# Expert slot count reduced from 256 to 192, with the hidden activations repacked so the 64-slot tail's high and low parts share one stationary tile

A Trainium2 kernel in raw Bass, reviewed for correctness before it was run.

## The reference

~~~python
import numpy as np
import jax
import jax.numpy as jnp
def _softmax(x, axis=-1):
    return jax.nn.softmax(x, axis=axis)
def _gelu(x):
    return jax.nn.gelu(x, approximate=True)
def _silu(x):
    return jax.nn.silu(x)
def _sigmoid(x):
    return jax.nn.sigmoid(x)
def _layernorm(x, axis=-1, eps=1e-05):
    m = jnp.mean(x, axis=axis, keepdims=True)
    v = jnp.var(x, axis=axis, keepdims=True)
    return (x - m) / jnp.sqrt(v + eps)
def _scatter_add(tgt, idx, src, axis=0):
    return tgt.at[idx].add(src)
def _segment_sum(src, seg, n):
    return jax.ops.segment_sum(src, seg, n)
kernel_name = 'mk_perceiver_d1_seqx_r2_ca53b5'
def setup_inputs(seed: int=0):
    np.random.seed(seed)
    _w = jnp.asarray
    def _rec_inputs():
        import jax
        import jax.numpy as jnp
        _rk = jax.random.key(seed)
        x = 7.22e-05 + 1 * jax.random.normal(jax.random.fold_in(_rk, 1), (8, 64, 512), jnp.float32)
        _lenS = 64 - jax.random.randint(jax.random.fold_in(_rk, 7), (8,), 0, max(1, 64 // 4) + 1, jnp.int32)
        _lenS2 = 1601 - jax.random.randint(jax.random.fold_in(_rk, 8), (8,), 0, max(1, 1601 // 4) + 1, jnp.int32)
        _ctx_1024P = jax.random.normal(jax.random.fold_in(_rk, 11), (8, 16, 512), jnp.float32)
        _ctx_1024c = jax.random.dirichlet(jax.random.fold_in(_rk, 511), 0.3 * jnp.ones((16,), jnp.float32), (8, 1601))
        _ctx_1024t = jnp.einsum('bsk,bkd->bsd', _ctx_1024c, _ctx_1024P)
        _ctx_1024t = _ctx_1024t * jax.lax.rsqrt(jnp.mean(jnp.square(_ctx_1024t)) + 1e-12) * 0.953939
        ctx_1024 = 4.13588e-05 + 0.999923 * (_ctx_1024t + 0.3 * jax.random.normal(jax.random.fold_in(_rk, 611), (8, 1601, 512), jnp.float32))
        _validS = jnp.arange(64)[None, :] < _lenS[:, None]
        _validS2 = jnp.arange(1601)[None, :] < _lenS2[:, None]
        _causal = jnp.tril(jnp.ones((64, 64), dtype=bool))
        mask_BxS2_ik0 = jnp.where(jnp.broadcast_to(_validS2[:, :], (8, 1601)), 0, 1).astype(jnp.int32)
        return (x, ctx_1024, mask_BxS2_ik0)
    x, ctx_1024, mask_BxS2_ik0 = _rec_inputs()
    def _L0_xattn_setup():
        import jax, jax.numpy as jnp
        import numpy as np
        B, LQ, LK, D = (4, 1024, 1024, 512)
        H = 16
        HD = D // H
        def _split_heads(x):
            b, l, _ = x.shape
            return x.reshape(b, l, H, HD).transpose(0, 2, 1, 3)
        key = jax.random.key(seed)
        ks = jax.random.split(key, 10)
        s = 0.02
        return {'hidden_states': jax.random.normal(ks[0], (B, LQ, D), jnp.float32), 'context': jax.random.normal(ks[1], (B, LK, D), jnp.float32), 'attention_mask': jax.random.randint(ks[2], (B, LK), 0, 2, jnp.int32), 'q_w': jax.random.normal(ks[3], (D, D), jnp.float32) * s, 'q_b': jnp.zeros((D,), jnp.float32), 'k_w': jax.random.normal(ks[4], (D, D), jnp.float32) * s, 'k_b': jnp.zeros((D,), jnp.float32), 'v_w': jax.random.normal(ks[5], (D, D), jnp.float32) * s, 'v_b': jnp.zeros((D,), jnp.float32)}
    _L0_xattn_all = _L0_xattn_setup()
    _L0_xattn_in = {k: v for k, v in _L0_xattn_all.items() if k in ('q_w', 'q_b', 'k_w', 'k_b', 'v_w', 'v_b')}
    del _L0_xattn_all
    def _L0_attn_setup():
        import jax, jax.numpy as jnp
        import numpy as np
        import math
        HIDDEN = 512
        NUM_LAYERS = 24
        INIT_RANGE = 0.02
        key = jax.random.key(seed)
        k1, k2 = jax.random.split(key)
        B, S, H = (4, 2048, HIDDEN)
        hidden_states = jax.random.normal(k1, (B, S, H), dtype=jnp.float32)
        std = INIT_RANGE / math.sqrt(2.0 * NUM_LAYERS * H)
        W_q = jax.random.normal(k2, (H, H), dtype=jnp.float32) * std
        return {'hidden_states': hidden_states, 'W_q': W_q}
    _L0_attn_all = _L0_attn_setup()
    _L0_attn_in = {k: v for k, v in _L0_attn_all.items() if k in ('W_q',)}
    del _L0_attn_all
    def _L0_ffn_setup():
        import jax, jax.numpy as jnp
        import numpy as np
        D_MODEL = 512
        D_FF = 2048
        NUM_EXPERTS = 8
        TOP_K = 2
        B, S = (4, 512)
        key = jax.random.key(seed)
        ks = jax.random.split(key, 8)
        scale_in = 1.0 / np.sqrt(D_MODEL)
        scale_ff = 1.0 / np.sqrt(D_FF)
        return {'x': jax.random.normal(ks[0], (B, S, D_MODEL), dtype=jnp.float32), 'gate_w': jax.random.normal(ks[1], (D_MODEL, NUM_EXPERTS), dtype=jnp.float32) * scale_in, 'gate_b': jnp.zeros((NUM_EXPERTS,), dtype=jnp.float32), 'w1': jax.random.normal(ks[2], (NUM_EXPERTS, D_MODEL, D_FF), dtype=jnp.float32) * scale_in, 'b1': jnp.zeros((NUM_EXPERTS, D_FF), dtype=jnp.float32), 'w2': jax.random.normal(ks[3], (NUM_EXPERTS, D_FF, D_MODEL), dtype=jnp.float32) * scale_ff, 'b2': jnp.zeros((NUM_EXPERTS, D_MODEL), dtype=jnp.float32)}
    _L0_ffn_all = _L0_ffn_setup()
    _L0_ffn_in = {k: v for k, v in _L0_ffn_all.items() if k in ('gate_w', 'gate_b', 'w1', 'b1', 'w2', 'b2')}
    del _L0_ffn_all
    return {'x': x, 'ctx_1024': ctx_1024, 'mask_BxS2_ik0': mask_BxS2_ik0, 'L0_xattn_q_w': _L0_xattn_in['q_w'], 'L0_xattn_q_b': _L0_xattn_in['q_b'], 'L0_xattn_k_w': _L0_xattn_in['k_w'], 'L0_xattn_k_b': _L0_xattn_in['k_b'], 'L0_xattn_v_w': _L0_xattn_in['v_w'], 'L0_xattn_v_b': _L0_xattn_in['v_b'], 'L0_attn_W_q': _L0_attn_in['W_q'], 'L0_ffn_gate_w': _L0_ffn_in['gate_w'], 'L0_ffn_gate_b': _L0_ffn_in['gate_b'], 'L0_ffn_w1': _L0_ffn_in['w1'], 'L0_ffn_b1': _L0_ffn_in['b1'], 'L0_ffn_w2': _L0_ffn_in['w2'], 'L0_ffn_b2': _L0_ffn_in['b2']}
def reference(x, ctx_1024, mask_BxS2_ik0, L0_xattn_q_w, L0_xattn_q_b, L0_xattn_k_w, L0_xattn_k_b, L0_xattn_v_w, L0_xattn_v_b, L0_attn_W_q, L0_ffn_gate_w, L0_ffn_gate_b, L0_ffn_w1, L0_ffn_b1, L0_ffn_w2, L0_ffn_b2):
    import jax
    import jax.numpy as jnp
    def _L0_xattn_ref(hidden_states, context, attention_mask, q_w, q_b, k_w, k_b, v_w, v_b):
        import jax, jax.numpy as jnp
        import numpy as np
        B, LQ, LK, D = (4, 1024, 1024, 512)
        H = 16
        HD = D // H
        def _split_heads(x):
            b, l, _ = x.shape
            return x.reshape(b, l, H, HD).transpose(0, 2, 1, 3)
        q = _split_heads(hidden_states @ q_w.T + q_b)
        k = _split_heads(context @ k_w.T + k_b)
        v = _split_heads(context @ v_w.T + v_b)
        scores = jnp.einsum('bhqd,bhkd->bhqk', q, k) / jnp.sqrt(jnp.float32(HD))
        mask = (attention_mask > 0)[:, None, None, :]
        scores = jnp.where(mask, -jnp.inf, scores)
        probs = jax.nn.softmax(scores, axis=-1)
        ctx = jnp.einsum('bhqk,bhkd->bhqd', probs, v)
        ctx = ctx.transpose(0, 2, 1, 3).reshape(ctx.shape[0], ctx.shape[2], H * HD)
        return ctx
    def _L0_attn_ref(hidden_states, W_q):
        import jax, jax.numpy as jnp
        import numpy as np
        import math
        HIDDEN = 512
        NUM_LAYERS = 24
        INIT_RANGE = 0.02
        q = jnp.einsum('bsh,oh->bso', hidden_states, W_q)
        pre_attn = jnp.einsum('bso,bto->bst', q, hidden_states)
        attention = jnp.einsum('bst,bth->bsh', pre_attn, hidden_states)
        return attention
    def _L0_ffn_ref(x, gate_w, gate_b, w1, b1, w2, b2):
        import jax, jax.numpy as jnp
        import numpy as np
        D_MODEL = 512
        D_FF = 2048
        NUM_EXPERTS = 8
        TOP_K = 2
        B, S = (4, 512)
        b, s, d = x.shape
        xf = x.reshape(-1, d)
        T = xf.shape[0]
        logits = xf @ gate_w + gate_b
        top_v, top_i = jax.lax.top_k(logits, TOP_K)
        top_w = jax.nn.softmax(top_v, axis=-1)
        cw = jnp.zeros((T, NUM_EXPERTS), dtype=x.dtype)
        cw = cw.at[jnp.arange(T)[:, None], top_i].add(top_w)
        out = jnp.zeros_like(xf)
        for e in range(NUM_EXPERTS):
            h = jax.nn.relu(xf @ w1[e] + b1[e])
            y = h @ w2[e] + b2[e]
            out = out + cw[:, e:e + 1] * y
        return out.reshape(b, s, d)
    x = x + _L0_xattn_ref(_layernorm(x, axis=-1), ctx_1024, mask_BxS2_ik0, L0_xattn_q_w, L0_xattn_q_b, L0_xattn_k_w, L0_xattn_k_b, L0_xattn_v_w, L0_xattn_v_b)
    x = x + _L0_attn_ref(_layernorm(x, axis=-1), L0_attn_W_q)
    x = x + _L0_ffn_ref(_layernorm(x, axis=-1), L0_ffn_gate_w, L0_ffn_gate_b, L0_ffn_w1, L0_ffn_b1, L0_ffn_w2, L0_ffn_b2)
    return x
_drawn_inputs = setup_inputs
def setup_inputs(seed=0):
    import zlib
    import numpy as np
    out = dict(_drawn_inputs(seed))
    spreads = {'L0_xattn_q_b': (0.0, 0.289),
     'L0_xattn_k_b': (0.0, 0.8),
     'L0_xattn_v_b': (0.0, 0.1),
     'L0_ffn_gate_b': (0.0, 0.1),
     'L0_ffn_b1': (0.0, 0.1),
     'L0_ffn_b2': (0.0, 0.1)}
    factors = {}
    for name, (base, spread) in spreads.items():
        noise = np.random.default_rng([zlib.crc32(name.encode()), seed]).standard_normal(out[name].shape)
        drawn = base * np.exp(spread * noise) if base else spread * noise
        out[name] = jnp.asarray(drawn.astype(out[name].dtype))
    for name, factor in factors.items():
        out[name] = (out[name] * factor).astype(out[name].dtype)
    return out
~~~

## The kernel before

This version passed the check below.

Parts that the change does not touch are left out, as marked.

~~~python
from contextlib import ExitStack
import concourse.bass as bass
from concourse import mybir
ALU = mybir.AluOpType
ACT = mybir.ActivationFunctionType
AX = mybir.AxisListType
F32 = mybir.dt.float32
F32R = mybir.dt.float32r
BF16 = mybir.dt.bfloat16
I32 = mybir.dt.int32
U32 = mybir.dt.uint32
P = 128
BANK = 512
B, S, D = 8, 64, 512
T = B * S
TT = T // P
C = D // P
LK = 1601
HD = 32
HPC = P // HD
KT = -(-LK // P)
KP = KT * P
KC = 402
NKC = 4
LKP = KC * NKC
CC = KP // NKC
E, F = 8, 2048
NP = F // 512
FC = 4
HB = FC // 2
SLOTS = 256
ST = SLOTS // P
BLOCKS = T // SLOTS
SCALE = float(HD) ** -0.5
EPS = 1e-5
LOWEST = -3.0e38
def steps_of(last):
    steps = []
    for h in range(2):
        v = [("v", h, j) for j in range((KT + 1) // 2)]
        k = [] if h and last else [("k", 1 - h, j) for j in range(2 * NKC)]
        s = [[("s", 4 * h + r, j) for j in range(NKC)] for r in range(4)]
        e = [("e", 4 * h + r, 0) for r in range(4)]
        d = [("d", 2 * h, 0)]
        r = [("r", 2 * h, 0), ("r", 2 * h + 1, 0)]
# ... lines 46 to 55 left out
STEPS = [steps_of(False), steps_of(True)]
ITEMS = [[s for s in steps if s[0] in "vskr"] for steps in STEPS]
KV = [[s for s in items if s[0] in "kv"] for items in ITEMS]
NW = len(ITEMS[0])
NKV = len(KV[0])
FIRST_K = 2 * NKC
NPT = 2 * (KT + 1)
PTD = 3
TPH = KT // 2 + 1
FILLED = (["att0", "att1", "att2", "att3", "b1", "turn0_0", "turn0_1", "q0_0", "q0_1", "turn0_2", "turn0_3",
           "pre0", "pre1", "own0", "own1", "q1_0", "q1_1", "turn1_0", "turn1_1", "pre2", "pre3", "own2", "own3",
           "turn1_2", "turn1_3", "logits", "earlier", "total", "places", "weights", "b2_0", "b2_1", "b2_2", "b2_3"])
COPIED = [n for n in FILLED if n[:4] == "turn" or n[0] == "q" or n == "b1"]
# ... lines 69 to 85 left out
RING = [[s for s in items if not spare(s)] for items in ITEMS]
# ... lines 87 to 97 left out
def layer(nc, x, ctxT, mask, qwT, kwT, vwT, wqT, bias3, gate_w, gate_b, w1, b1, w2, b2, out):
    with ExitStack() as top:
        def sem(name):
            return top.enter_context(nc.semaphore(name))
        def sb(stack, name, shape, dt):
            return stack.enter_context(nc.sbuf_tensor(name, shape, dt))
        work = [top.enter_context(nc.psum_tensor(f"work{i}", [P, BANK], F32)) for i in range(4)]
        ptp = [top.enter_context(nc.psum_tensor(f"ptp{i}", [P, BANK], F32)) for i in range(3)]
        pv = top.enter_context(nc.psum_tensor("pv", [P, BANK], F32))
# ... lines 107 to 134 left out
        with ExitStack() as m:
# ... lines 136 to 153 left out
            iota_s = sb(m, "iota_s", [P, SLOTS], F32)
            slot_id = sb(m, "slot_id", [P, BLOCKS, ST], F32)
            ones16 = sb(m, "ones16", [P, P], BF16)
            before = sb(m, "before", [P, P], BF16)
            wts = sb(m, "wts", [P, 4, TT], F32)
            best = sb(m, "best", [P, 2, TT, E], F32)
            chosen = sb(m, "chosen", [P, TT, E], BF16)
            place = sb(m, "place", [P, TT, BLOCKS * E], F32)
            total = sb(m, "total", [P, 4], F32)
            crowded = sb(m, "crowded", [P, 1], I32)
            cw = sb(m, "cw", [P, TT, E], F32)
            cw2 = sb(m, "cw2", [P, TT, E], F32)
            cwT = sb(m, "cwT", [E, T], F32)
            placeT = sb(m, "placeT", [E, T], F32)
            place_e = sb(m, "place_e", [E, T], F32R)
            ones_e = sb(m, "ones_e", [E, P], F32R)
            xn = [sb(m, f"xn_{n}", [P, TT, D], F32R) for n in ("hi", "lo")]
            w1s = [sb(m, f"w1_{n}", [P, 2, C, 512], F32R) for n in ("hi", "lo")]
            hf = sb(m, "hf", [P, FC, SLOTS], F32)
            w2s = [sb(m, f"w2_{n}", [P, 2, FC, D], F32R) for n in ("hi", "lo")]
            with ExitStack() as m2:
                gT = sb(m2, "gT", [P, C, T], F32)
                pre = sb(m2, "pre", [P, TT, P], F32)
            hs = [sb(m, f"h_{n}", [P, 2, FC, SLOTS], F32R) for n in ("hi", "lo")]
            xg = [sb(m, f"xg_{n}", [P, C, SLOTS], F32R) for n in ("hi", "lo")]
            pick = sb(m, "pick", [P, TT, SLOTS], F32R)
            put = sb(m, "put", [P, ST, T], F32R)
        vwraw = pr[:, 1:3, 0:D * C // 2].rearrange("p a (b n) -> p a b n", n=D)
        ld_x, ld_b = sem("x_loaded"), sem("biases_loaded")
        ld_qw, ld_vw = sem("q_weight_loaded"), sem("v_weight_loaded")
        ld_kw = [sem(f"k_weight_half_loaded{h}") for h in range(2)]
        ld_raw = [sem(f"context_chunk_loaded{i}") for i in range(2)]
        ld_mask = sem("mask_loaded")
        consts = sem("constants_ready")
        chain = sem("vector_step")
        ln1 = sem("x_normalised")
# ... lines 190 to 218 left out
        placeT_done, flag_done = sem("places_transposed"), sem("crowded_ready")
        pick_done, xg_full, xg_hi, xg_lo = sem("pick_ready"), sem("gathered"), sem("gathered_hi"), sem("gathered_lo")
        row_done, row_full, put_done = sem("expert_places_ready"), sem("places_broadcast"), sem("put_ready")
        y_hi, y_lo, y_put = sem("output_hi"), sem("output_lo"), sem("output_scattered")
# ... lines 223 to 226 left out
        w1_hi, w1_lo, w2_hi, w2_lo = sem("w1_hi"), sem("w1_lo"), sem("w2_hi"), sem("w2_lo")
        h_full, h_relu, h_hi, h_lo = sem("hidden_full"), sem("hidden_relu"), sem("hidden_hi"), sem("hidden_lo")
        p2_used = sem("w2_piece_used")
        y_out = sem("expert_output_added")
        stored = sem("output_stored")
        LASTB, LASTE = B - 1, E - 1
        yb = ptp + [pv]
        block = top.enter_context(nc.Block())
        def own(eng, sem, value):
            eng.wait_ge(sem, value)
            if not isinstance(value, int):
                eng.nop(nofuse=True)
        def overflow(eng, experts):
            eng.wait_ge(flag_done, 1)
            with eng.If(eng.value_load(crowded[0:1, 0:1], min_val=0, max_val=1) > 0):
                experts(1)
                eng.nop(nofuse=True)
        @block.sync
        def _(sp):
            def load_chunk(b, k, first=False):
                if not first:
                    own(sp, c_lo, NKC * b + k - 1)
                src = ctxT[b:b + 1] if isinstance(b, int) else ctxT[bass.ds(b, 1)]
                sp.dma_start(raw[:, k % 2], src[:, :, k * CC:(k + 1) * CC].rearrange(
                    "o (c p) n -> p (o c) n", p=P)).then_inc(ld_raw[k % 2], 16)
            def load_mask(b):
                src = mask[b:b + 1, :] if isinstance(b, int) else mask[bass.ds(b, 1), :]
                sp.dma_start(pr[:, 0, 0:LK].bitcast(I32), src.broadcast_to([P, LK])).then_inc(ld_mask, 16)
            sp.dma_start(brow[:], bias3).then_inc(ld_b, 16)
            def load_kw(h):
                cols = slice(h * D // 2, (h + 1) * D // 2)
                sp.dma_start(kwraw[:, :, cols], kwT[:, cols].rearrange("(c p) n -> p c n", p=P)).then_inc(ld_kw[h], 16)
            load_kw(0)
            load_chunk(0, 0, True)
            load_chunk(0, 1, True)
            sp.dma_start(xin[:], x.rearrange("(t p) d -> p t d", p=P)).then_inc(ld_x, 16)
            load_chunk(0, 2)
# ... lines 264 to 296 left out
            def expert(ph, e, fresh=False, last=False):
                for p in range(NP):
# ... lines 299 to 302 left out
                    load_w2(ph, e, p, fresh and p < 2)
            def experts(ph):
                load_w1(ph, 0, 0, ph == 0)
                expert(ph, 0, ph == 0)
# ... lines 307 to 315 left out
        def _(pool):
            pool.memset(ident[:], 0.0).then_inc(consts, 1)
            pool.memset(ones[:], 1.0).then_inc(consts, 1)
            pool.wait_ge(consts, 2)
            pool.affine_select(out=ident[:], in_=ident[:], compare_op=ALU.not_equal, fill=1.0, base=0,
                               pattern=[[-1, P]], channel_multiplier=1).then_inc(consts, 1)
            for q in qbd:
                pool.memset(q[:].bitcast(F32), 0.0).then_inc(consts, 1)
            pool.memset(pr[:, :, LKP:KP], 0.0).then_inc(consts, 1)
            pool.wait_ge(consts, 6)
            def ctx_lo(b, k):
                own(pool, c_hi, NKC * b + k + 1)
                sl = slice(k * CC, (k + 1) * CC)
                pool.tensor_tensor(cx[1][:, :, sl], raw[:, k % 2], cx[0][:, :, sl].bitcast(F32),
                                   ALU.subtract).then_inc(c_lo, 1)
            pool.wait_ge(c_lo, 1)
            for k in range(1, NKC):
                ctx_lo(0, k)
            with pool.Fori(1, B) as b:
                for k in range(NKC):
                    ctx_lo(b, k)
            pool.wait_ge(c_lo, NKC * B)
            pool.sem_inc(att_over, 1)
            pool.wait_ge(att_over, 4)
            pool.memset(pre[:], 0.0).then_inc(zeroed, 1)
            pool.iota(iota_e[:], pattern=[[0, TT], [1, E]], base=0, channel_multiplier=0,
                      allow_small_or_imprecise_dtypes=True).then_inc(zeroed, 1)
            pool.iota(iota_s[:], pattern=[[1, SLOTS]], base=1, channel_multiplier=0,
                      allow_small_or_imprecise_dtypes=True).then_inc(zeroed, 1)
            pool.iota(slot_id[:], pattern=[[SLOTS, BLOCKS], [P, ST]], base=1, channel_multiplier=1,
                      allow_small_or_imprecise_dtypes=True).then_inc(zeroed, 1)
            pool.memset(ones16[:], 1.0).then_inc(zeroed, 1)
            pool.wait_ge(zeroed, 5)
            pool.affine_select(out=before[:], in_=ones16[:], compare_op=ALU.is_gt, fill=0.0, base=0,
                               pattern=[[1, P]], channel_multiplier=-1).then_inc(zeroed, 1)
            for t in range(TT):
                pool.wait_ge(x_hi, t + 1)
                pool.tensor_tensor(xn[1][:, t], hn[:, t], xn[0][:, t].bitcast(F32), ALU.subtract).then_inc(x_lo, 1)
            def expert(ph, e, fresh=False):
                n = e + E * ph
                for p in range(NP):
                    if not (fresh and p < 2):
                        own(pool, p2_used, NP * n + p - 1)
                    for f in range(FC):
                        own(pool, h_relu, FC * (NP * n + p) + f + 1)
                        pool.tensor_copy(hs[0][:, p % 2, f], hf[:, f]).then_inc(h_hi, 1)
            def experts(ph):
                expert(ph, 0, ph == 0)
                with pool.Fori(1, E) as e:
                    expert(ph, e)
            experts(0)
            overflow(pool, experts)
        @block.scalar
        def _(act):
            def copy(dst, src, signal):
                act.activation(dst, src, ACT.Copy).then_inc(signal, 1)
            def ctx_hi(b, k):
                act.wait_ge(ld_raw[k % 2], 16 * (2 * b + k // 2 + 1))
                copy(cx[0][:, :, k * CC:(k + 1) * CC], raw[:, k % 2], c_hi)
            def root(o, ts):
                act.wait_ge(var_done, o)
                act.activation(stat[:, 44 + ts[0]:45 + ts[-1]], stat[:, 40 + ts[0]:41 + ts[-1]],
                               ACT.Sqrt).then_inc(root_done, 1)
            def key_hi(h, j, bank):
                k, m = j // 2, j % 2
                act.activation(kk[0][:, m, k * KC:(k + 1) * KC], work[bank][:, 0:KC], ACT.Identity,
                               bias=biasT[:, C + 2 * h + m:C + 2 * h + m + 1]).then_inc(kv_hi, 1)
            def kv_item(b, last, step):
# ... lines 384 to 419 left out
            for c in range(C):
                act.wait_ge(t_full, C + 2 + c)
                act.activation(qT[:, c], yb[c][:], ACT.Identity, bias=biasT[:, c:c + 1]).then_inc(q_done, 1)
            def exponentials(b, r):
                act.wait_ge(nmx_done, 8 * b + r + 1)
# ... lines 425 to 432 left out
            LAST_READ = {(CC * (k + 1) - 1) // (2 * P): k for k in range(NKC)}
# ... lines 434 to 457 left out
            def w1_part(ph, e, p, fresh=False):
                s, n = p % 2, e + E * ph
                act.wait_ge(ld_w1[s], 16 * (2 * n + p // 2 + 1))
                if not fresh:
                    act.wait_ge(h_full, HB * (NP * n + p - 1))
                copy(w1s[0][:, s], w1raw[:, s], w1_hi)
            def w2_part(ph, e, p, fresh=False):
                s, n = p % 2, e + E * ph
                act.wait_ge(ld_w2[s], 16 * (2 * n + p // 2 + 1))
                if not fresh:
                    act.wait_ge(p2_used, NP * n + p - 1)
                copy(w2s[0][:, s], w2raw[:, s], w2_hi)
            def first_weights(p):
# ... lines 471 to 495 left out
            inputs_hi(half(0))
            q_copied(1)
            turned(1, 0)
            turned(1, 1)
            root(5, half(1))
            turned(1, 2)
            turned(1, 3)
            inputs_hi(half(1))
            first_weights(1)
            def gathered(n):
                for i in range(2):
                    act.wait_ge(xg_full, 2 * n + i + 1)
                    copy(xg[0][:, 2 * i:2 * i + 2], work[2 + i][:].rearrange("p (c n) -> p c n", c=2), xg_hi)
            def outputs(n):
                act.wait_ge(p2_used, NP * (n + 1))
                if not (isinstance(n, int) and n == 0):
                    act.wait_ge(y_put, TT * n)
                for i in range(ST):
                    copy(ys[0][:, i], yb[i][:], y_hi)
            def expert(ph, e, fresh=False, first=False, last=False):
                n = e + E * ph
                for p in range(NP):
                    if p == NP - 1 and not last:
                        w1_part(ph, e + 1, 0)
                    if p < NP - 1 and not (fresh and p == 0):
                        w1_part(ph, e, p + 1)
                    if not (fresh and p < 2):
                        w2_part(ph, e, p)
                    for f in range(FC):
                        c = FC * (NP * n + p) + f
                        if f % 2 == 0:
                            act.wait_ge(h_full, HB * (NP * n + p) + f // 2 + 1)
                        if not (fresh and p == 0):
                            act.wait_ge(h_lo, c - 3)
                        col = 16 * e + FC * p + f
                        bias = b1T[:, col:col + 1] if isinstance(e, int) else b1T[:, bass.ds(col, 1)]
# ... lines 532 to 535 left out
                if not last:
                    gathered(n + 1)
            def experts(ph):
                if ph:
                    w1_part(ph, 0, 0)
# ... lines 541 to 551 left out
        def _(pe):
            PASSES = ((0, 0), (0, 1), (1, 0))
# ... lines 554 to 686 left out
            def self_products(u):
# ... lines 688 to 691 left out
                for t in half(u):
                    pe.wait_ge(pre_done, 2 * (t + 1))
                    pe.matmul(work[t][:], pre[:, t], hn[:, t], start=True, stop=True).then_inc(m_full, 1)
            def logits(ts):
                for t in ts:
                    pe.wait_ge(m_out, copied(f"turn1_{t}"))
                    last = plain(work[0][:, t * E:(t + 1) * E], lambda c: hT[:, c, t * P:(t + 1) * P],
                                 lambda c: gw[:, c])
                return last
            turn_tiles(0, half(0))
            q_products(0)
            pe.wait_ge(m_out, copied("b1"))
            turn_tiles(0, half(1))
            self_products(0)
            q_products(1)
            turn_tiles(1, half(0))
            self_products(1)
            pe.wait_ge(ld2[2], 16)
            logits(half(0))
            turn_tiles(1, half(1))
            logits(half(1)).then_inc(m_full, 1)
            pe.wait_ge(zeroed, 6)
            pe.wait_ge(chosen_done, 1)
            for t in range(TT):
                for u in range(t + 1):
                    last = pe.matmul(work[1][:, t * E:(t + 1) * E], (before if u == t else ones16)[:], chosen[:, u],
                                     start=(u == 0), stop=(u == t))
            last.then_inc(m_full, 1)
            for t in range(TT):
                last = pe.matmul(yb[0][:, 0:E], ones16[:], chosen[:, t],
                                 start=(t == 0), stop=(t == TT - 1))
            last.then_inc(m_full, 1)
            def gather(n):
                pe.wait_ge(pick_done, TT * (n + 1))
                for c in range(C):
                    dst = work[2 + c // 2][:, (c % 2) * SLOTS:(c % 2 + 1) * SLOTS]
                    for t in range(TT):
                        for i in range(2):
# ... lines 730 to 733 left out
            def places(n):
                pe.wait_ge(row_done, n + 1)
                pe.wait_ge(y_out, TT * (n + 1))
                pe.matmul(yb[2][:], ones_e[:], place_e[:], start=True, stop=True).then_inc(row_full, 1)
            def scatter(n):
                pe.wait_ge(put_done, ST * (n + 1))
                pe.wait_ge(y_lo, ST * (n + 1))
                for t in range(TT):
                    if t >= 2:
# ... lines 743 to 748 left out
            def hidden(n, p, fresh=False):
                s = p % 2
                pe.wait_ge(w1_lo, NP * n + p + 1)
                if p == 0:
                    pe.wait_ge(xg_lo, 2 * (n + 1))
                for f in range(FC):
                    if f % 2 == 0 and not fresh:
                        pe.wait_ge(h_relu, FC * (NP * n + p) + f - 2)
                    last = products(work[f // 2][:, (f % 2) * SLOTS:(f % 2 + 1) * SLOTS],
                             lambda i, c: w1s[i][:, s, c, f * P:(f + 1) * P],
                             lambda i, c: xg[i][:, c])
                    if f % 2:
                        last.then_inc(h_full, 1)
            def second(n, p):
                s = p % 2
                pe.wait_ge(w2_lo, NP * n + p + 1)
                if p == 0:
                    if isinstance(n, int) and n == 0:
                        pe.wait_ge(y_out, TT)
                    else:
                        pe.wait_ge(y_lo, ST * n)
                for f in range(FC):
                    pe.wait_ge(h_lo, FC * (NP * n + p) + f + 1)
                    for st in range(ST):
                        for i, k in PASSES:
                            last = pe.matmul(yb[st][:], hs[i][:, s, f, st * P:(st + 1) * P], w2s[k][:, s, f],
                                             start=(p == 0 and f == 0 and (i, k) == (0, 0)),
                                             stop=(p == NP - 1 and f == FC - 1 and (i, k) == (1, 0)))
                last.then_inc(p2_used, 1)
            def biases():
                pe.wait_ge(cwT_done, 1)
                pe.wait_ge(ld2[5], 16)
                for t in range(TT):
                    pe.matmul(yb[t][:], cwT[:, t * P:(t + 1) * P], b2s[:], start=True, stop=True).then_inc(m_full, 1)
            def turn_rows():
                for t in range(TT):
                    last = pe.transpose(yb[2][0:E, t * P:(t + 1) * P], place[:, t, 0:E], ident[:])
                last.then_inc(m_full, 1)
                pe.wait_ge(cw_done, 1)
                for t in range(TT):
                    last = pe.transpose(yb[3][0:E, t * P:(t + 1) * P], cw[:, t], ident[:])
                last.then_inc(m_full, 1)
            def expert(n, first=False, last=False):
                for p in range(NP):
                    if p == 2 and not last:
                        gather(n + 1)
                    if p == 2:
                        places(n)
                    if p < NP - 1:
                        hidden(n, p + 1)
                    elif not last:
# ... lines 800 to 803 left out
                    if p == 0 and not first:
                        scatter(n - 1)
            def experts(ph):
                gather(E * ph)
                hidden(E * ph, 0, ph == 0)
# ... lines 809 to 819 left out
        def _(dve):
# ... lines 821 to 826 left out
            def layer_norm(src, dst, signal, o, ts=range(TT)):
# ... lines 828 to 835 left out
                v, root, y, z = (stat[:, c + ts[0]:c + 1 + ts[-1]] for c in (40, 44, 32, 48))
                dve.tensor_scalar(v, mv[:, ts[0]:ts[-1] + 1, 1], EPS, None, ALU.add).then_inc(var_done, 1)
                dve.wait_ge(root_done, o)
                for ins in (lambda: dve.reciprocal(y, root),
# ... lines 840 to 845 left out
                for t in ts:
                    dve.tensor_scalar(dst[:, t], src[:, t], mv[:, t, 0:1], stat[:, 32 + t:33 + t],
                                      ALU.subtract, ALU.mult).then_inc(signal, 1)
            def convert_mask(b):
                dve.wait_ge(ld_mask, 16 * (b + 1))
                dve.tensor_scalar(negmask[:, 0:LK], pr[:, 0, 0:LK].bitcast(I32), 0.0, LOWEST,
                                  ALU.is_gt, ALU.mult).then_inc(mask_done, 1)
            def weight_lo(i, w, whole):
                dve.wait_ge(w_hi, i)
                dve.tensor_tensor(w[1], whole, w[0].bitcast(F32), ALU.subtract).then_inc(w_lo, 1)
            def kw_lo(h):
                cols = slice(h * D // 2, (h + 1) * D // 2)
# ... lines 858 to 861 left out
            dve.tensor_tensor(cx[1][:, :, 0:CC], raw[:, 0], cx[0][:, :, 0:CC].bitcast(F32),
                              ALU.subtract).then_inc(c_lo, 1)
            dve.wait_ge(ld_x, 16)
            layer_norm(xin, xin, ln1, 1)
            def key_lo(h, j, bank):
# ... lines 867 to 869 left out
                dve.scalar_tensor_tensor(out=kk[1][:, m, sl], in0=work[bank][:, 0:KC],
                                         scalar=biasT[:, col:col + 1], in1=kk[0][:, m, sl].bitcast(F32),
                                         op0=ALU.add, op1=ALU.subtract).then_inc(w_free, 1)
            def query_blocks(b, h):
                def parts(a):
# ... lines 875 to 878 left out
                for a in range(HPC):
                    src, (hi, lo) = parts(a)
                    dve.tensor_copy(hi, src).then_inc(qbd_done, 1)
                own(dve, qbd_done, (2 * b + h) * 2 * HPC + HPC)
                for a in range(HPC):
                    src, (hi, lo) = parts(a)
                    dve.tensor_tensor(lo, src, hi.bitcast(F32), ALU.subtract).then_inc(qbd_done, 1)
            def item(b, last, step):
                kind, a, k = step
# ... lines 888 to 892 left out
                elif kind == "v":
                    n = min(2, KT - 2 * k)
                    dve.tensor_tensor(vv[1][:, 2 * k:2 * k + n, :],
                                      bank[:, 0:n * 2 * P].rearrange("p (n d) -> p n d", n=n),
                                      vv[0][:, 2 * k:2 * k + n, :].bitcast(F32), ALU.subtract).then_inc(w_free, 1)
                elif kind == "s":
                    own(dve, w_full, count(b, last, step))
                    sl = slice(k * KC, (k + 1) * KC)
                    dve.tensor_tensor_reduce(pr[:, a % 4, sl], bank[:, 0:KC], negmask[:, sl], SCALE, LOWEST,
                                             ALU.add, ALU.max, smx[:, a, k:k + 1]).then_inc(w_free, 1)
                    if k == NKC - 1:
                        dve.wait_ge(w_free, count(b, last, step))
                        dve.tensor_reduce(nmx[:, a:a + 1], smx[:, a], AX.X, ALU.max,
                                          negate=True).then_inc(raw_nmx, 1)
                        own(dve, raw_nmx, 8 * b + a + 1)
                        dve.tensor_scalar(nmx[:, a:a + 1], nmx[:, a:a + 1], 1024.0, 1 / 1024.0,
# ... lines 909 to 912 left out
            def reciprocal(b, r):
                dve.wait_ge(exp_done, 8 * b + r + 1)
                dve.reciprocal(rinv[:, r:r + 1], rsum[:, r:r + 1]).then_inc(rinv_done, 1)
                dve.wait_ge(rinv_done, 8 * b + r + 1)
                dve.tensor_scalar(diag[:, r % 4], ident[:], rinv[:, r:r + 1], None, ALU.mult).then_inc(diag_done, 1)
            def pt_item(b, j):
                dve.wait_ge(pt_hi, NPT * b + j + 1)
                n = min(2, KT - 2 * (j % TPH))
                dve.tensor_tensor(pt[1][:, j % PTD, 0:n],
                                  ptp[j % PTD][:, 0:n * 2 * P].rearrange("p (n d) -> p n d", n=n),
                                  pt[0][:, j % PTD, 0:n].bitcast(F32), ALU.subtract).then_inc(pt_lo, 1)
            def group_out(b, last, g):
                dve.wait_ge(pt_used, NPT * b + TPH * (g + 1) + PTD)
# ... lines 926 to 969 left out
            def w1_part(n, p):
                s = p % 2
                dve.wait_ge(w1_hi, NP * n + p + 1)
                dve.tensor_tensor(w1s[1][:, s], w1raw[:, s], w1s[0][:, s].bitcast(F32),
                                  ALU.subtract).then_inc(w1_lo, 1)
            def w2_part(n, p):
                s = p % 2
                dve.wait_ge(w2_hi, NP * n + p + 1)
                dve.tensor_tensor(w2s[1][:, s], w2raw[:, s], w2s[0][:, s].bitcast(F32),
                                  ALU.subtract).then_inc(w2_lo, 1)
            def add(name, ts):
                for t in ts:
                    dve.wait_ge(m_full, filled(f"{name}{t}"))
                    step(dve.tensor_tensor(xs[:, t], xs[:, t], work[t][:], ALU.add))
                join()
            def blocks(ts):
                for t in ts:
                    dve.wait_ge(m_full, filled(f"pre{t}"))
                    for a in range(2):
                        r = slice(S * a, S * (a + 1))
                        dve.tensor_copy(pre[r, t, r], yb[t][r, r]).then_inc(pre_done, 1)
            for u in range(2):
                add("att", half(u))
                layer_norm(xs, hn, ln2, 2 + u, half(u))
            w1_part(0, 0)
            w2_part(0, 0)
            dve.wait_ge(zeroed, 6)
            for u in range(2):
                blocks(half(u))
                add("own", half(u))
                layer_norm(xs, hn, ln2, 4 + u, half(u))
            dve.wait_ge(ld2[3], 16)
            dve.wait_ge(m_full, filled("logits"))
            dve.tensor_copy(ones_e[:], ones[0:E, :]).then_inc(placeT_done, 1)
            step(dve.tensor_tensor(logit[:], work[0][:, 0:TT * E].rearrange("p (t e) -> p t e", t=TT), gb[:], ALU.add))
            join()
            for t in range(TT):
                step(dve.max(top8[:, t], logit[:, t]))
            join()
            for t in range(TT):
                step(dve.max_index(idx8[:, t], top8[:, t], logit[:, t]))
            dve.tensor_tensor(wts[:, 0], top8[:, :, 1], top8[:, :, 0], ALU.subtract).then_inc(gate_diff, 1)
            join()
            step(dve.tensor_copy(idxf[:], idx8[:]))
# ... lines 1014 to 1017 left out
            join()
            dve.tensor_tensor(chosen[:], best[:, 0], best[:, 1], ALU.add).then_inc(chosen_done, 1)
            dve.wait_ge(m_full, filled("earlier"))
            dve.wait_ge(chosen_done, 1)
            dve.scalar_tensor_tensor(out=place[:, :, 0:E], in0=work[1][:, 0:TT * E].rearrange("p (t e) -> p t e", t=TT),
                                     scalar=1.0, in1=chosen[:], op0=ALU.add, op1=ALU.mult).then_inc(place_done, 1)
            dve.wait_ge(place_done, 1)
            def picks(n):
                for t in range(TT):
                    col = place[:, t, n:n + 1] if isinstance(n, int) else place[:, t, bass.ds(n, 1)]
                    dve.tensor_scalar(pick[:, t], iota_s[:], col, None, ALU.is_equal).then_inc(pick_done, 1)
            def gathered(n):
                for i in range(2):
                    dve.wait_ge(xg_hi, 2 * n + i + 1)
                    dve.tensor_tensor(xg[1][:, 2 * i:2 * i + 2], work[2 + i][:].rearrange("p (c n) -> p c n", c=2),
                                      xg[0][:, 2 * i:2 * i + 2].bitcast(F32), ALU.subtract).then_inc(xg_lo, 1)
            def row(n, e):
                mine = ident[0:E, e:e + 1] if isinstance(e, int) else ident[0:E, bass.ds(e, 1)]
                dve.tensor_scalar(place_e[:], placeT[:], mine, None, ALU.mult).then_inc(row_done, 1)
            def puts(ph, n):
                dve.wait_ge(row_full, n + 1)
                for st in range(ST):
                    dve.tensor_scalar(put[:, st], yb[2][:], slot_id[:, ph, st:st + 1], None,
                                      ALU.is_equal).then_inc(put_done, 1)
            def outputs(n):
                for i in range(ST):
                    dve.wait_ge(y_hi, ST * n + i + 1)
                    dve.tensor_tensor(ys[1][:, i], yb[i][:], ys[0][:, i].bitcast(F32), ALU.subtract).then_inc(y_lo, 1)
            def add_outputs(n, e):
                dve.wait_ge(y_out, TT * (n + 1))
                for t in range(TT):
                    dve.wait_ge(y_put, TT * n + t + 1)
                    col = cw[:, t, e:e + 1] if isinstance(e, int) else cw[:, t, bass.ds(e, 1)]
                    dve.scalar_tensor_tensor(out=xs[:, t], in0=yb[2 + t % 2][:], scalar=col, in1=xs[:, t],
                                             op0=ALU.mult, op1=ALU.add).then_inc(y_out, 1)
            def biases():
                for t in range(TT):
                    dve.wait_ge(m_full, filled(f"b2_{t}"))
                    dve.tensor_tensor(xs[:, t], xs[:, t], yb[t][:], ALU.add).then_inc(y_out, 1)
            def expert(ph, e, fresh=False, first=False, last=False):
                n = e + E * ph
                for p in range(NP):
                    if p == NP - 1 and not last:
                        w1_part(n + 1, 0)
                    if p < NP - 1 and not (fresh and p == 0):
                        w1_part(n, p + 1)
                    if not (fresh and p < 2):
                        w2_part(n, p)
                    for f in range(FC):
                        c = FC * (NP * n + p) + f
                        dve.wait_ge(h_hi, c + 1)
                        dve.tensor_tensor(hs[1][:, p % 2, f], hf[:, f], hs[0][:, p % 2, f].bitcast(F32),
                                          ALU.subtract).then_inc(h_lo, 1)
                    if p == 0 and not first:
                        outputs(n - 1)
                    if p == 0 and isinstance(n, int) and n == 0:
                        biases()
                    if p == 1:
                        if not first:
                            add_outputs(n - 1, e - 1)
                        row(n, e)
                        if not last:
                            picks(n + 1)
                    if p == 2:
                        puts(ph, n)
                if not last:
                    gathered(n + 1)
            def experts(ph):
                if ph:
                    w1_part(E * ph, 0)
                    picks(E * ph)
                    gathered(E * ph)
                expert(ph, 0, ph == 0, first=True)
                with dve.Fori(1, LASTE) as e:
                    expert(ph, e)
                expert(ph, LASTE, last=True)
                outputs(E * ph + LASTE)
                add_outputs(E * ph + LASTE, LASTE)
                dve.wait_ge(y_out, TT * (E * (ph + 1) + 1))
            picks(0)
            w1_part(0, 1)
            w2_part(0, 1)
            dve.wait_ge(gate_exp, 1)
            step(dve.tensor_scalar(wts[:, 0], wts[:, 1], 1.0, None, ALU.add))
            step(dve.tensor_scalar(place[:, :, E:2 * E], place[:, :, 0:E], -float(SLOTS), None, ALU.add))
            join()
            step(dve.reciprocal(wts[:, 2], wts[:, 0]))
            join()
            step(dve.tensor_tensor(wts[:, 3], wts[:, 1], wts[:, 2], ALU.mult))
            gathered(0)
            dve.wait_ge(m_full, filled("total"))
            step(dve.tensor_reduce(total[:, 0:1], yb[0][:, 0:E], AX.X, ALU.max))
            join()
            for k, dst in ((0, cw), (1, cw2)):
                step(dve.tensor_tensor(dst[:], best[:, k], wts[:, 2 + k].rearrange("p (t o) -> p t o", o=1)
                                       .broadcast_to([P, TT, E]), ALU.mult))
            join()
            dve.tensor_tensor(cw[:], cw[:], cw2[:], ALU.add).then_inc(cw_done, 1)
            dve.tensor_scalar(crowded[:], total[:, 0:1], float(SLOTS), None, ALU.is_gt).then_inc(flag_done, 1)
            dve.wait_ge(m_full, filled("places"))
            step(dve.tensor_copy(placeT[:], yb[2][0:E, :]))
            dve.wait_ge(m_full, filled("weights"))
            dve.tensor_copy(cwT[:], yb[3][0:E, :]).then_inc(cwT_done, 1)
            join()
            experts(0)
            overflow(dve, experts)
            dve.sem_inc(result_done, 1)
def kernel(**inputs):
# ... lines 1126 to 1132 left out
    arrays = {
# ... lines 1134 to 1137 left out
        "gate_w": a("L0_ffn_gate_w"), "gate_b": np.tile(a("L0_ffn_gate_b"), TT).reshape(1, TT * E),
# ... lines 1139 to 1142 left out
    args = [nc.dram_tensor(n, v.shape, mybir.dt.from_np(v.dtype), kind="ExternalInput").ap()
            for n, v in arrays.items()]
    out = nc.dram_tensor("out", (T, D), F32, kind="ExternalOutput").ap()
# ... lines 1146 to 1149 left out
~~~

## The change

Each expert now takes 192 token slots per block instead of 256, which shrinks the gather, the hidden products and the splitting work. The 64 tail slots put their high and low halves side by side in one 128-column stationary operand, so the second projection needs five matmuls per hidden chunk instead of six. Both halves land on separate output rows. The scatter matrix carries the same slot numbers on lanes 0–63 and 64–127 and so adds the halves together, and overflow now covers up to three blocks of slots.

~~~diff
--- before.py
+++ after.py
@@ -27,11 +27,13 @@
 E, F = 8, 2048
 NP = F // 512
 FC = 4
 HB = FC // 2
-SLOTS = 256
-ST = SLOTS // P
-BLOCKS = T // SLOTS
+SLOTS = 192
+ST = 2
+TAIL = SLOTS - P
+BLOCKS = -(-T // SLOTS)
+LANES = (slice(0, P), slice(P, 2 * P), slice(2 * P, 2 * P + TAIL), slice(2 * P + TAIL, 3 * P))
 SCALE = float(HD) ** -0.5
 EPS = 1e-5
 LOWEST = -3.0e38
 def steps_of(last):
@@ -173,9 +175,9 @@
             w2s = [sb(m, f"w2_{n}", [P, 2, FC, D], F32R) for n in ("hi", "lo")]
             with ExitStack() as m2:
                 gT = sb(m2, "gT", [P, C, T], F32)
                 pre = sb(m2, "pre", [P, TT, P], F32)
-            hs = [sb(m, f"h_{n}", [P, 2, FC, SLOTS], F32R) for n in ("hi", "lo")]
+            hs = sb(m, "h", [P, 2, FC, 3 * P], F32R)
             xg = [sb(m, f"xg_{n}", [P, C, SLOTS], F32R) for n in ("hi", "lo")]
             pick = sb(m, "pick", [P, TT, SLOTS], F32R)
             put = sb(m, "put", [P, ST, T], F32R)
         vwraw = pr[:, 1:3, 0:D * C // 2].rearrange("p a (b n) -> p a b n", n=D)
@@ -238,9 +240,10 @@
                 eng.nop(nofuse=True)
         def overflow(eng, experts):
             eng.wait_ge(flag_done, 1)
             with eng.If(eng.value_load(crowded[0:1, 0:1], min_val=0, max_val=1) > 0):
-                experts(1)
+                for ph in range(1, BLOCKS):
+                    experts(ph)
                 eng.nop(nofuse=True)
         @block.sync
         def _(sp):
             def load_chunk(b, k, first=False):
@@ -341,12 +344,15 @@
             pool.iota(iota_e[:], pattern=[[0, TT], [1, E]], base=0, channel_multiplier=0,
                       allow_small_or_imprecise_dtypes=True).then_inc(zeroed, 1)
             pool.iota(iota_s[:], pattern=[[1, SLOTS]], base=1, channel_multiplier=0,
                       allow_small_or_imprecise_dtypes=True).then_inc(zeroed, 1)
-            pool.iota(slot_id[:], pattern=[[SLOTS, BLOCKS], [P, ST]], base=1, channel_multiplier=1,
-                      allow_small_or_imprecise_dtypes=True).then_inc(zeroed, 1)
+            pool.iota(slot_id[:, :, 0], pattern=[[SLOTS, BLOCKS]], base=1, channel_multiplier=1,
+                      allow_small_or_imprecise_dtypes=True)
+            for lanes in (slice(0, TAIL), slice(TAIL, P)):
+                pool.iota(slot_id[lanes, :, 1], pattern=[[SLOTS, BLOCKS]], base=1 + P, channel_multiplier=1,
+                          allow_small_or_imprecise_dtypes=True).then_inc(zeroed, 1)
             pool.memset(ones16[:], 1.0).then_inc(zeroed, 1)
-            pool.wait_ge(zeroed, 5)
+            pool.wait_ge(zeroed, 6)
             pool.affine_select(out=before[:], in_=ones16[:], compare_op=ALU.is_gt, fill=0.0, base=0,
                                pattern=[[1, P]], channel_multiplier=-1).then_inc(zeroed, 1)
             for t in range(TT):
                 pool.wait_ge(x_hi, t + 1)
@@ -357,9 +363,10 @@
                     if not (fresh and p < 2):
                         own(pool, p2_used, NP * n + p - 1)
                     for f in range(FC):
                         own(pool, h_relu, FC * (NP * n + p) + f + 1)
-                        pool.tensor_copy(hs[0][:, p % 2, f], hf[:, f]).then_inc(h_hi, 1)
+                        pool.tensor_copy(hs[:, p % 2, f, LANES[0]], hf[:, f, 0:P])
+                        pool.tensor_copy(hs[:, p % 2, f, LANES[2]], hf[:, f, P:SLOTS]).then_inc(h_hi, 1)
             def experts(ph):
                 expert(ph, 0, ph == 0)
                 with pool.Fori(1, E) as e:
                     expert(ph, e)
@@ -504,9 +511,9 @@
             first_weights(1)
             def gathered(n):
                 for i in range(2):
                     act.wait_ge(xg_full, 2 * n + i + 1)
-                    copy(xg[0][:, 2 * i:2 * i + 2], work[2 + i][:].rearrange("p (c n) -> p c n", c=2), xg_hi)
+                    copy(xg[0][:, 2 * i:2 * i + 2], work[2 + i][:, 0:2 * SLOTS].rearrange("p (c n) -> p c n", c=2), xg_hi)
             def outputs(n):
                 act.wait_ge(p2_used, NP * (n + 1))
                 if not (isinstance(n, int) and n == 0):
                     act.wait_ge(y_put, TT * n)
@@ -709,9 +716,9 @@
             pe.wait_ge(ld2[2], 16)
             logits(half(0))
             turn_tiles(1, half(1))
             logits(half(1)).then_inc(m_full, 1)
-            pe.wait_ge(zeroed, 6)
+            pe.wait_ge(zeroed, 7)
             pe.wait_ge(chosen_done, 1)
             for t in range(TT):
                 for u in range(t + 1):
                     last = pe.matmul(work[1][:, t * E:(t + 1) * E], (before if u == t else ones16)[:], chosen[:, u],
@@ -768,13 +775,12 @@
                     else:
                         pe.wait_ge(y_lo, ST * n)
                 for f in range(FC):
                     pe.wait_ge(h_lo, FC * (NP * n + p) + f + 1)
-                    for st in range(ST):
-                        for i, k in PASSES:
-                            last = pe.matmul(yb[st][:], hs[i][:, s, f, st * P:(st + 1) * P], w2s[k][:, s, f],
-                                             start=(p == 0 and f == 0 and (i, k) == (0, 0)),
-                                             stop=(p == NP - 1 and f == FC - 1 and (i, k) == (1, 0)))
+                    for st, i, k in ((0, 0, 0), (0, 0, 1), (0, 1, 0), (1, 2, 0), (1, 2, 1)):
+                        last = pe.matmul(yb[st][:], hs[:, s, f, i * P:(i + 1) * P], w2s[k][:, s, f],
+                                         start=(p == 0 and f == 0 and (i, k) in ((0, 0), (2, 0))),
+                                         stop=(p == NP - 1 and f == FC - 1 and (i, k) in ((1, 0), (2, 1))))
                 last.then_inc(p2_used, 1)
             def biases():
                 pe.wait_ge(cwT_done, 1)
                 pe.wait_ge(ld2[5], 16)
@@ -992,9 +998,9 @@
                 add("att", half(u))
                 layer_norm(xs, hn, ln2, 2 + u, half(u))
             w1_part(0, 0)
             w2_part(0, 0)
-            dve.wait_ge(zeroed, 6)
+            dve.wait_ge(zeroed, 7)
             for u in range(2):
                 blocks(half(u))
                 add("own", half(u))
                 layer_norm(xs, hn, ln2, 4 + u, half(u))
@@ -1028,9 +1034,9 @@
                     dve.tensor_scalar(pick[:, t], iota_s[:], col, None, ALU.is_equal).then_inc(pick_done, 1)
             def gathered(n):
                 for i in range(2):
                     dve.wait_ge(xg_hi, 2 * n + i + 1)
-                    dve.tensor_tensor(xg[1][:, 2 * i:2 * i + 2], work[2 + i][:].rearrange("p (c n) -> p c n", c=2),
+                    dve.tensor_tensor(xg[1][:, 2 * i:2 * i + 2], work[2 + i][:, 0:2 * SLOTS].rearrange("p (c n) -> p c n", c=2),
                                       xg[0][:, 2 * i:2 * i + 2].bitcast(F32), ALU.subtract).then_inc(xg_lo, 1)
             def row(n, e):
                 mine = ident[0:E, e:e + 1] if isinstance(e, int) else ident[0:E, bass.ds(e, 1)]
                 dve.tensor_scalar(place_e[:], placeT[:], mine, None, ALU.mult).then_inc(row_done, 1)
@@ -1065,10 +1071,12 @@
                         w2_part(n, p)
                     for f in range(FC):
                         c = FC * (NP * n + p) + f
                         dve.wait_ge(h_hi, c + 1)
-                        dve.tensor_tensor(hs[1][:, p % 2, f], hf[:, f], hs[0][:, p % 2, f].bitcast(F32),
-                                          ALU.subtract).then_inc(h_lo, 1)
+                        dve.tensor_tensor(hs[:, p % 2, f, LANES[1]], hf[:, f, 0:P], hs[:, p % 2, f, LANES[0]].bitcast(F32),
+                                          ALU.subtract)
+                        dve.tensor_tensor(hs[:, p % 2, f, LANES[3]], hf[:, f, P:SLOTS],
+                                          hs[:, p % 2, f, LANES[2]].bitcast(F32), ALU.subtract).then_inc(h_lo, 1)
                     if p == 0 and not first:
                         outputs(n - 1)
                     if p == 0 and isinstance(n, int) and n == 0:
                         biases()
@@ -1098,9 +1106,11 @@
             w1_part(0, 1)
             w2_part(0, 1)
             dve.wait_ge(gate_exp, 1)
             step(dve.tensor_scalar(wts[:, 0], wts[:, 1], 1.0, None, ALU.add))
-            step(dve.tensor_scalar(place[:, :, E:2 * E], place[:, :, 0:E], -float(SLOTS), None, ALU.add))
+            for ph in range(1, BLOCKS):
+                step(dve.tensor_scalar(place[:, :, ph * E:(ph + 1) * E], place[:, :, 0:E], -float(ph * SLOTS), None,
+                                       ALU.add))
             join()
             step(dve.reciprocal(wts[:, 2], wts[:, 0]))
             join()
             step(dve.tensor_tensor(wts[:, 3], wts[:, 1], wts[:, 2], ALU.mult))
~~~

## The check

The check is the build for the chip, then a run in the instruction-level simulator with its race detector on. The run must end, and the outputs must be finite and agree with the reference within bounds. The ways it can end:

A. it passes
B. a data race: two accesses to the same memory (SBUF, PSUM or DRAM) that nothing orders, a PSUM bank conflict among them
C. a semaphore race: a wait that different increments can meet, or an increment or clear that is not ordered with a wait and can change what the wait sees
D. deadlock or hang: instructions wait on each other for ever, whether the build finds the cycle, the simulator stops, or the run times out
E. NaN or inf turns up in an output or on the way
F. wrong values: finite, but they differ from the reference by more than the check allows
G. a read of memory that was never written or still holds another tile's data, or an access out of bounds
H. the build refuses the kernel: no space, an operand or instruction that the hardware rules do not allow, or a check of the builder such as low-precision accumulation
I. the chip stops the program with an error

## The review, before the run

**Packing.** `LANES` is 0:128, 128:256, 256:320 and 320:384, which fills the last dimension of `hs` with no gap, so no unwritten column reaches PE. Pool writes lanes 0 and 2; DVE writes lanes 1 and 3. Tile `i=2` is columns 256:384, so `yb[1]` rows 0–63 hold the high tail and rows 64–127 the low tail. Both meet `w2s[0]` and `w2s[1]`, so the tail gains the low×low term and loses nothing.

**Accumulation flags.** `yb[0]` starts at (0,0) and stops at (1,0). `yb[1]` starts at (2,0) and stops at (2,1). They are separate banks, and `last` is the final matmul of the five.

**Scatter.** `slot_id[:, ph, 0]` is 1+p+192·ph. Column 1 is 129..192 on lanes 0–63 and must be 129..192 again on lanes 64–127. That requires iota's channel index to count from the operand's first partition; the two-call form with one base relies on it. An absolute index would give 193..256 and drop the low tail.

**Instructions without an increment.** Three have none: the first `slot_id` iota, Pool's copy to `LANES[0]`, and DVE's subtraction into `LANES[1]`. Their readers wait on the next instruction of the same engine (`zeroed`, `h_hi`, `h_lo`). This is safe if an engine's completions are in order. The passing version already depends on that: PE covers many matmuls with `last.then_inc`, and counted waits on `h_hi` and `h_lo` need ordered increments. No pair is a same-engine read after write: DVE's first subtraction reads lane 0 only after `dve.wait_ge(h_hi, c + 1)`, and its second reads lane 2. This place deserves the least trust, together with the iota.

**Counts.** `zeroed` gets pre, iota_e, iota_s, two tail iotas and ones16, which is 6, then `affine_select`, which is 7. The waits are 6, 7 and 7. `h_hi` and `h_lo` still rise once per f, so `c + 1`, `c - 3` and PE's `f + 1` keep their meaning. `ST` stays 2, so the `y_hi`, `y_lo` and `put_done` counts hold.

**Reuse of `hs`.** Pool waits for `p2_used` at NP·n+p−1 before refilling a half. DVE's writes follow `h_hi` and are ordered behind that. `hf[:, f]` is rewritten after `h_lo` reaches c−3, which is the second subtraction of its previous use.

**Overlay.** `gT` (8 KiB) and `pre` (2 KiB) share space with what follows `m2`. `hs` is now 2·4·384·4 = 12 KiB, so it alone covers both, and `xg`, `pick` and `put` stay clear. The first `hs` write follows `h_relu`, hence PE's hidden products, which come after PE's reads of `gT` and `pre`. Earlier buffers shift slightly because `iota_s`, `place` and `hf` changed size. Pool's writes there follow `att_over`, and DVE's `pre` writes follow `zeroed`; ACT's early weight writes are not shown. The net SBUF need of the buffers after attention falls.

**PSUM.** Gather and hidden use columns 0:192 and 192:384 of one 512-column bank. Both gather readers were narrowed to `0:2 * SLOTS`, so columns 384:512 are not read. The start-flag order inside a bank is unchanged. The PSUM page's bank-wide clearing of written bits is harmless because the two groups run one after the other.

**Selection and overflow.** `place` has 24 columns; blocks 1 and 2 are written before `join()`. The largest column index is 23. With 512 tokens, top 2 of 8, the mean load is 128 per expert, and the small biases make more than 192 unlikely. If it happens, every engine runs phases 1 and 2, with waits linear in n. `slot_id` has three blocks, so 512 tokens fit in 576 slots.

**Build rules.** Partition starts are 0 and 64, the stationary width is 128, and the moving widths are 192 and 512. `hs` is float32r written directly and read by DVE through a bitcast.

Chances: A 79%, B 8%, C 1%, D 2%, E 1%, F 5%, G 1%, H 2%, I 1%.

Forecast: A.

## The result

The version failed with a data race.

~~~text
RaceCondition: Serialization hazard (Pool instruction with Q7 core 4 writing SBUF partitions 64-79 then Pool instruction with Q7 core 0 writing SBUF partitions 64-79): the earlier instruction is Pool instruction #46 and engine Pool is only synchronized with Pool instructions through #42 when the current instruction issues; two Q7 cores both reading, or both writing, the same 16 SBUF partitions at the same time can corrupt data and hang the Pool engine (seen on trn2 hardware). Make the Pool engine wait for the earlier instruction's completion before it issues the current one.
Earlier instruction:
I-532 :  PL Iota out=[dt.float32@slot_id_set:[[6, 128], [2, 3]]] pattern=[[192, 3]] base=1 channel_multiplier=1 
Current instruction:
I-534 :  PL Iota out=[dt.float32@slot_id_set+385:[[6, 64], [2, 3]]] pattern=[[192, 3]] base=129 channel_multiplier=1  update:S[late_constants_ready]++1
~~~

## The repair

A later version passed the same check. Against the failing version:

~~~diff
--- before.py
+++ after.py
@@ -339,23 +339,24 @@
                     ctx_lo(b, k)
             pool.wait_ge(c_lo, NKC * B)
             pool.sem_inc(att_over, 1)
             pool.wait_ge(att_over, 4)
             pool.memset(pre[:], 0.0).then_inc(zeroed, 1)
             pool.iota(iota_e[:], pattern=[[0, TT], [1, E]], base=0, channel_multiplier=0,
                       allow_small_or_imprecise_dtypes=True).then_inc(zeroed, 1)
             pool.iota(iota_s[:], pattern=[[1, SLOTS]], base=1, channel_multiplier=0,
                       allow_small_or_imprecise_dtypes=True).then_inc(zeroed, 1)
-            pool.iota(slot_id[:, :, 0], pattern=[[SLOTS, BLOCKS]], base=1, channel_multiplier=1,
-                      allow_small_or_imprecise_dtypes=True)
-            for lanes in (slice(0, TAIL), slice(TAIL, P)):
-                pool.iota(slot_id[lanes, :, 1], pattern=[[SLOTS, BLOCKS]], base=1 + P, channel_multiplier=1,
-                          allow_small_or_imprecise_dtypes=True).then_inc(zeroed, 1)
+            pool.iota(slot_id[:], pattern=[[SLOTS, BLOCKS], [P, ST]], base=1, channel_multiplier=1,
+                      allow_small_or_imprecise_dtypes=True).then_inc(zeroed, 1)
+            pool.wait_ge(zeroed, 4)
+            pool.tensor_scalar(slot_id[TAIL:P, :, 1], slot_id[TAIL:P, :, 1], -float(TAIL), None,
+                               ALU.add).then_inc(zeroed, 1)
+            pool.wait_ge(zeroed, 5)
             pool.memset(ones16[:], 1.0).then_inc(zeroed, 1)
             pool.wait_ge(zeroed, 6)
             pool.affine_select(out=before[:], in_=ones16[:], compare_op=ALU.is_gt, fill=0.0, base=0,
                                pattern=[[1, P]], channel_multiplier=-1).then_inc(zeroed, 1)
             for t in range(TT):
                 pool.wait_ge(x_hi, t + 1)
                 pool.tensor_tensor(xn[1][:, t], hn[:, t], xn[0][:, t].bitcast(F32), ALU.subtract).then_inc(x_lo, 1)
             def expert(ph, e, fresh=False):
                 n = e + E * ph
~~~

## Why

**The fault.** Three Pool instructions fill `slot_id` with no wait between them:

`pool.iota(slot_id[:, :, 0], pattern=[[SLOTS, BLOCKS]], base=1, channel_multiplier=1,`

`for lanes in (slice(0, TAIL), slice(TAIL, P)):`

The message prints two of them. I-532 has `[[6, 128], [2, 3]]`: 128 partitions from partition 0, elements 0, 2 and 4 of a six-element row. It is the column 0 iota, the one without `then_inc`. I-534 has offset 385 = 64·6 + 1 and 64 partitions, so it covers partitions 64–127, elements 1, 3 and 5. It is the second trip of the `lanes` loop, with `slice(TAIL, P)`.

**No byte is shared.** The two instructions write different columns. The hazard goes by Q7 core and by group of 16 partitions. In I-532, which starts at partition 0, core 4 writes partitions 64–79. In I-534, which starts at partition 64, the message gives partitions 64–79 to core 0. So the cores are dealt out from the operand's first partition, and moving the start moves each group to another core.

Pool's queue order does not hold core 0 back until core 4 has finished. Nothing else does either: the tool finds Pool synchronised only through #42, while I-532 is #46. Counting back, `pre`, `iota_e`, `iota_s` and the column 0 iota fit #43 to #46, which puts the last synchronisation before the `pre` memset.

The first `lanes` trip starts at partition 0, as I-532 does. Its cores keep their own groups, which agrees with the message naming the second trip.

**A second site of the same kind.** After I-534 comes `pool.memset(ones16[:], 1.0)`, over 128 partitions from 0, again with no wait between. By the same rule its cores 4–7 would meet cores 0–3 of I-534 on partitions 64–127. The run stopped at the earlier pair, so this one was not run.

**The repair.** One iota over all 128 partitions with `pattern=[[SLOTS, BLOCKS], [P, ST]]` replaces the three. Column 1 then holds 129 + p + 192·ph on every lane. `pool.tensor_scalar(slot_id[TAIL:P, :, 1], ...)` subtracts 64 on partitions 64–127, which gives 129..192 plus 192·ph there.

That instruction still starts at partition 64, so the two waits are what remove the hazard:

- `pool.wait_ge(zeroed, 4)` needs `pre`, `iota_e`, `iota_s` and the `slot_id` iota to be complete. It orders the iota's cores 4–7 before the reads and writes of the subtraction.
- `pool.wait_ge(zeroed, 5)` needs the subtraction complete before the `ones16` memset returns to a start at 0.

This is a cure: each change of start partition now follows the completion of the instruction in front of it. The `then_inc` on the iota is needed so that the wait has something to count. An increment alone would not have ordered the pair.

Replacing the split iotas by an iota and a subtraction is a choice of arithmetic, and is not what orders the cores. The total stays 7 increments, so the 6 and 7 waits elsewhere did not change. The packing of `hs` and the five matmuls are untouched, and the passing run accepted them. The extra overflow phases are untouched too, but they stand under an `If`, and nothing printed shows that the run entered them.

**Not settled.** No run shows whether keeping the three iotas, with an increment on the first and waits around the last, would pass. Nor does any run show whether an iota starting at partition 64 counts its channel from 64.

## On a chip

The tool message says such a pair can corrupt data and hang the Pool engine, and that this was seen on trn2 hardware, so this is more than a checker's objection. The Trainium skill's GPSIMD Engine Reference supports half of the mechanism: consecutive Pool instructions are no barrier between the cores. It also says that core k serves partitions 16k to 16k+15 of every instruction, which as written would give partitions 64–79 to core 4 both times, so the numbering of cores from the operand's start rests on the message. The page's measured harm is a stale read. That two iotas writing different bytes do harm on a chip rests on the message alone.

## The review in hindsight

The review gave B 8% and forecast A. The sentence "This is safe if an engine's completions are in order." answers for readers that wait on a later instruction, and the passing run kept two of the three instructions it covers. What is missing is that completions in order do not keep Pool's eight cores apart while they run: the review listed the column 0 `slot_id` iota only as an instruction whose reader waits on a later one.

The next check, "No pair is a same-engine read after write", asked only about reads. Two writes by different Q7 cores to one group of partitions were never considered. "Partition starts are 0 and 64" was noted as a build rule and went no further.

The review did place the iota among the least trusted lines, but for its channel index and the low tail's values, which is a different fault.

Before any run, the code showed a full-width `pool.iota`, then one on `slice(TAIL, P)`, then a full-width `pool.memset`, with no `wait_ge` between them. The skill's GPSIMD page warns that nothing but an instruction's own implementation synchronises the eight cores between Pool instructions. That the cores are counted from the operand's start comes only from the message, and the page's fixed map of cores to partitions reads the other way, but a start that moves from 0 to 64 was reason to ask.

## What to carry to other kernels

When a change splits a full-width GPSIMD instruction by partition, list the start partition of each Pool instruction around it that Pool has not yet waited for, not just the one next to it. Where the start moves and the partitions overlap, give the earlier instructions increments and make Pool wait for them, and do the same on the way back to full width. Different columns do not help, because the checker judged this pair by core and 16-partition group. Queue order on Pool is not order between its eight cores.
